# A change to a kernel

A Trainium2 kernel in Tile for eight cores. Each change is traced through the code before it is run; then its result is given, and at the end why.

## The inputs

From the reference program:

~~~python
kernel_name = 'mk_flamingo_gated_d1_seqx_r8_84c938'
~~~

The reference program's inputs, by name, type and shape, before any split over the cores:

~~~text
x: bfloat16 [32, 128, 128]
ctx_1024: bfloat16 [32, 128, 128]
g_xattn: bfloat16 [1]
g_ffn: bfloat16 [1]
L0_xattn_W_qkv: bfloat16 [128, 384]
L0_xattn_b_qkv: bfloat16 [384]
L0_xattn_W_out: bfloat16 [128, 128]
L0_xattn_b_out: bfloat16 [128]
L0_ffn_Wg: bfloat16 [128, 8]
L0_ffn_W1: bfloat16 [8, 128, 512]
L0_ffn_b1: bfloat16 [8, 512]
L0_ffn_W2: bfloat16 [8, 512, 128]
L0_ffn_b2: bfloat16 [8, 128]
~~~

## The kernel

This version passes the check below.

~~~python
import ml_dtypes
import numpy as np
import concourse.bass as bass
from concourse import mybir
from concourse.kernels.custom_comms.operand import get_peer_info
from concourse.libnrt import ArmIdentity
ALL = ("core_a", "core_b", "hbm")
F32, BF16, U32, I16, I32 = mybir.dt.float32, mybir.dt.bfloat16, mybir.dt.uint32, mybir.dt.int16, mybir.dt.int32
AF, OP, AX = mybir.ActivationFunctionType, mybir.AluOpType, mybir.AxisListType
NB = 4
H, HD = 16, 8
E, FF, CAP = 8, 512, 512
C = 128
C2 = 32
TINY, HUGE = 1e-25, 1e25
EPS = 1e-5
SCALE = HD ** -0.5
def input_shard_spec():
    return {"x": (ALL, None, None), "ctx_1024": (ALL, None, None)}
def host_consts():
    e = np.arange(8)
    bf = np.zeros((128, 132), np.float32)
    bf[:, :128] = np.eye(128)
    bf[np.arange(128), 128 + (np.arange(128) // 8) % 4] = 1.0
    tri = np.zeros((128, 392), np.float32)
    tok = np.array([2 * (p % 64) + p // 64 for p in range(128)])
    tri[:, 0:128] = E * (tok[:, None] < tok[None, :])
    tri[:, 128:256] = E
    tri[:, 256:384] = np.eye(128) - 1.0 / 128
    tri[0, 384:392] = e
    f = np.zeros((128, 18), np.float32)
    f[:, 0:8] = e
    f[:, 8:16] = np.arange(128)[:, None] * E + e
    for i in range(2):
        f[:, 16 + i] = (C + np.arange(128) % C2) * E + 4 * i + np.arange(128) // C2
    slots = (np.arange(C)[None, :] * E + e[:, None]).reshape(1, -1)
    return bf, tri, f, slots
def kernel(tc, ins, outs):
    nc = tc.nc
    out = outs[0]
    phys = {ArmIdentity(k, n=128).logical: ArmIdentity(k, n=128).pa for k in range(128)}
    bfc, tric, fc, slotc = host_consts()
    b16 = ml_dtypes.bfloat16
    c_bf = nc.inline_tensor(bfc.astype(b16))
    c_tri = nc.inline_tensor(tric.astype(b16))
    c_f = nc.inline_tensor(fc)
    c_idf = nc.inline_tensor(np.eye(128, dtype=np.float32))
    c_io = nc.inline_tensor(slotc.astype(np.int16))
    c_lt = nc.inline_tensor(np.tril(np.ones((8, 8), np.float32), -1))
    ET = mybir.EngineType
    with tc.sbuf_pool(name="sb", bufs=1) as sb, tc.sbuf_pool(name="wk", bufs=3) as wk, \
         tc.psum_pool(name="psO", bufs=1) as psO, tc.psum_pool(name="psM", bufs=2) as psM, tc.psum_pool(name="psA", bufs=4) as psA, \
         tc.manual_schedule(engines={ET.PE, ET.Activation, ET.DVE, ET.Pool}):
        T = lambda shape, dt, nm: sb.tile(shape, dt, name=nm)
        pm = lambda shape, dt: psM.tile(shape, dt, name="pm")
        po = lambda shape, dt: psO.tile(shape, dt, name="o")
        pl = lambda shape, dt: psO.tile(shape, dt, name="l")
        def mm(o, lhsT, rhs, start=True, stop=True):
            nc.tensor.matmul(o, lhsT=lhsT, rhs=rhs, start=start, stop=stop)
        ctx, x = T([128, NB, 128], BF16, "ctx"), T([128, NB, 136], BF16, "x")
        cb, tri = T([128, 132], BF16, "cb"), T([128, 392], BF16, "tri")
        wqkv, cf = T([128, 384], BF16, "wqkv"), T([128, 18], F32, "cf")
        bqkv, bout, brow = T([128, 3], BF16, "bqkv"), T([128, 1], BF16, "bout"), T([1, 128], BF16, "brow")
        g2, wout, wg = T([128, 2], BF16, "g2"), T([128, 128], BF16, "wout"), T([128, E], BF16, "wg")
        bb, crow = T([128, 128], BF16, "bb"), T([128, 136], BF16, "crow")
        idf, io = T([128, 128], F32, "idf"), T([128, E * C], I16, "io")
        lt = T([128, 8], F32, "lt")
        w1 = [T([128, 4, FF], BF16, f"w1_{i}") for i in range(2)]
        w2 = [T([128, 4, 4, 128], BF16, f"w2_{i}") for i in range(2)]
        epst, onet, wm = T([128, 1], F32, "epst"), T([128, 1], F32, "onet"), T([128, 512], BF16, "wm")
        va = T([128, NB, H, HD + 1], BF16, "va")
        nc.vector.memset(wm[:], 0.0)
        nc.vector.memset(epst[:], EPS)
        nc.vector.memset(onet[:], 1.0)
        nc.vector.memset(x[:, :, 128:136], 0.0)
        nc.vector.memset(crow[:], 0.0)
        nc.vector.memset(bb[:], 0.0)
        nc.vector.memset(va[:, :, :, HD:HD + 1], 1.0)
        xv = ins["x"].rearrange("b (m i) d -> i m b d", i=2)
        for i in range(2):
            nc.sync.dma_start(out=x[64 * i:64 * i + 64, :, 0:128], in_=xv[i])
        nc.gpsimd.dma_start(out=cb[:], in_=c_bf[:, :])
        nc.sync.dma_start(out=ctx[:], in_=ins["ctx_1024"].rearrange("b n d -> n b d"))
        nc.scalar.preload_act_table_set("natural_log_exp_and_others")
        nc.gpsimd.dma_start(out=g2[:, 0:1], in_=ins["g_xattn"].rearrange("(o g) -> o g", o=1).to_broadcast([128, 1]))
        nc.gpsimd.dma_start(out=brow[:], in_=ins["L0_xattn_b_out"].rearrange("(o p) -> o p", o=1))
        nc.sync.dma_start(out=wqkv[:], in_=ins["L0_xattn_W_qkv"][:, :])
        nc.gpsimd.dma_start(out=g2[:, 1:2], in_=ins["g_ffn"].rearrange("(o g) -> o g", o=1).to_broadcast([128, 1]))
        nc.sync.dma_start(out=bqkv[:], in_=ins["L0_xattn_b_qkv"].rearrange("(t p) -> p t", p=128))
        nc.sync.dma_start(out=wout[:], in_=ins["L0_xattn_W_out"][:, :])
        nc.sync.dma_start(out=tri[:], in_=c_tri[:, :])
        nc.sync.dma_start(out=wg[:], in_=ins["L0_ffn_Wg"][:, :])
        nc.sync.dma_start(out=bout[:], in_=ins["L0_xattn_b_out"].rearrange("(p o) -> p o", o=1))
        nc.sync.dma_start(out=cf[:], in_=c_f[:, :])
        nc.sync.dma_start(out=io[:], in_=c_io[:, :].to_broadcast([128, E * C]))
        nc.sync.dma_start(out=idf[:], in_=c_idf[:, :])
        nc.sync.dma_start(out=bb[0:32], in_=ins["L0_ffn_b1"].rearrange("e (j p) -> (e j) p", p=128))
        nc.sync.dma_start(out=bb[32:40], in_=ins["L0_ffn_b2"][:, :])
        for i in range(2):
            nc.sync.dma_start(out=w1[i][:], in_=ins["L0_ffn_W1"][4 * i:4 * i + 4].rearrange("e p f -> p e f"))
            nc.sync.dma_start(out=w2[i][:], in_=ins["L0_ffn_W2"][4 * i:4 * i + 4].rearrange("e (j p) h -> p e j h", p=128))
        pid = nc.sync.partition_id()
        nc.sync.dma_start(out=lt[:], in_=c_lt[bass.ds(pid, 1), :].to_broadcast([128, 8]))
        ident, cmask = cb[:, 0:128], cb[:, 128:132]
        ustrict, ones8, center = tri[:, 0:128], tri[:, 128:256], tri[:, 256:384]
        off_row = tri[:, 384:392]
        row = lambda k: ident[:, k:k + 1].to_broadcast([128, 128])
        iota8, pe8, pe2 = cf[:, 0:8], cf[:, 8:16], cf[:, 16:18]
        mv, rs = T([128, NB, 2], F32, "mv"), T([128, NB], F32, "rs")
        mv2, rs2 = T([128, NB, 2], F32, "mv2"), T([128, NB], F32, "rs2")
        xh, qT, qx = T([128, NB, 128], BF16, "xh"), T([128, NB, 128], BF16, "qT"), T([128, NB, 4, 128], BF16, "qx")
        bqkv_f, cmf, bqm = T([128, 3], F32, "bqkv_f"), T([128, 4], F32, "cmf"), T([128, 4], F32, "bqm")
        kT, ctxT = T([128, NB * 128], BF16, "kT"), T([128, NB * 128], BF16, "ctxT")
        xT = T([128, NB + 1, 128], BF16, "xT")
        x1 = T([128, NB, 136], F32, "x1")
        xh2 = T([128, NB, 128], BF16, "xh2")
        mx, mi = T([128, NB, 8], F32, "mx"), T([128, NB, 8], U32, "mi")
        oh, lgs = T([128, NB, E], BF16, "oh"), T([128, NB, E], F32, "lgs")
        sl = T([128, NB], F32, "sl")
        P = T([128, NB, E * C], BF16, "P")
        PT = T([128, E, NB * 128], BF16, "PT")
        nm, b1f = T([128, NB], F32, "nm"), T([128, 4 * E], F32, "b1f")
        recs, odd, odds = T([128, NB, H], F32, "recs"), T([128, NB * H], F32, "odd"), T([128, NB * H], BF16, "odds")
        def rstd(r, m, lo, hi):
            nc.scalar.activation(out=r[:, lo:hi], in_=m[:, lo:hi, 1], func=AF.Ln, bias=epst[:])
            nc.scalar.activation(out=r[:, lo:hi], in_=r[:, lo:hi], func=AF.Exp, scale=-0.5)
        def norm(eng, dst, src, m, r, b):
            eng.tensor_scalar(out=dst, in0=src, scalar1=m[:, b, 0:1], scalar2=r[:, b:b + 1], op0=OP.subtract, op1=OP.mult)
        pa = lambda shape, dt: psA.tile(shape, dt, name="a")
        def filler(n, cols=256):
            w = pa([128, 512], F32)
            for _ in range(n):
                mm(w[:, 0:cols], wm[:, 0:128], wm[:, 0:cols])
        def kbias(lo, hi):
            nc.scalar.activation(out=kT[:, lo:hi], in_=kp[:, lo:hi], func=AF.Identity, bias=bqkv_f[:, 1:2])
        def mask_q(b, n):
            nc.gpsimd.tensor_tensor(out=qx[:, b, 0:n], in0=qT[:, b].unsqueeze(1).to_broadcast([128, n, 128]), in1=cmask[:, 0:n].unsqueeze(2).to_broadcast([128, n, 128]), op=OP.mult)
        pts, os_, ats, opls = {}, {}, {}, {}
        def scores(b, r):
            s = pa([128, 512], F32)
            mm(s[:], kT[32 * r:32 * r + 32, b * 128:(b + 1) * 128], qx[32 * r:32 * r + 32, b].rearrange("p c q -> p (c q)"))
            pt = wk.tile([128, 4, 128], BF16, name="pt", bufs=8)
            nc.scalar.activation(out=pt[:].rearrange("p h q -> p (h q)"), in_=s[:], func=AF.Exp, scale=SCALE)
            pts[b, r] = pt
        filler(9)
        qp0, ctp0, ctp1 = [pa([128, 128], F32) for _ in range(2)], pm([128, 128], BF16), pm([128, NB - 1, 128], BF16)
        kp = po([128, NB * 128], F32)
        xhT = T([128, NB, 128], BF16, "xhT")
        tg = T([128, 2], F32, "tg")
        woutl, boutg = T([128, 136], BF16, "woutl"), T([128, 1], BF16, "boutg")
        wgh, wgl = T([128, E], BF16, "wgh"), T([128, E], BF16, "wgl")
        def stats2(a, b):
            st = [wk.tile([128, 6], F32, name="st") for _ in range(2)]
            for k, c in enumerate((a, b)):
                nc.vector.bn_stats(out=st[k][:], in_=x[:, c, 0:128])
            for k, c in enumerate((a, b)):
                nc.vector.bn_aggr(out=mv[:, c], in_=st[k][:])
        nc.gpsimd.tensor_scalar(out=tg[:], in0=g2[:], scalar1=40.0, scalar2=2.0, op0=OP.min, op1=OP.mult)
        stats2(0, 1)
        rstd(rs, mv, 0, 2)
        nc.vector.tensor_copy(out=cmf[:], in_=cmask)
        stats2(2, 3)
        nc.tensor.transpose(ctp0[:], ctx[:, 0], ident)
        for b in range(1, NB):
            nc.tensor.transpose(ctp1[:, b - 1], ctx[:, b], ident)
        for b in range(2):
            norm(nc.vector, xh[:, b], x[:, b, 0:128], mv, rs, b)
        wtp = pl([128, NB, 128], BF16)
        for b in range(NB):
            nc.tensor.transpose(wtp[:, b], x[:, b, 0:128], ident)
        xtp = pa([128, 2, 128], BF16)
        nc.tensor.transpose(xtp[:, 0], xh[:, 0], ident)
        nc.scalar.activation(out=ctxT[:, 0:128], in_=ctp0[:], func=AF.Copy)
        nc.scalar.activation(out=tg[:], in_=tg[:], func=AF.Exp)
        nc.scalar.activation(out=rs[:, 2:4], in_=mv[:, 2:4, 1], func=AF.Ln, bias=epst[:])
        nc.scalar.activation(out=tg[:], in_=tg[:], func=AF.Ln, bias=onet[:])
        nc.scalar.activation(out=rs[:, 2:4], in_=rs[:, 2:4], func=AF.Exp, scale=-0.5)
        nc.scalar.activation(out=tg[:], in_=tg[:], func=AF.Exp, scale=-1.0)
        nc.scalar.activation(out=ctxT[:, 128:512], in_=ctp1[:].rearrange("p b n -> p (b n)"), func=AF.Copy)
        nc.tensor.transpose(xtp[:, 1], xh[:, 1], ident)
        nc.vector.tensor_copy(out=bqkv_f[:], in_=bqkv[:])
        nc.vector.tensor_scalar(out=bqm[:], in0=cmf[:], scalar1=bqkv_f[:, 0:1], scalar2=None, op0=OP.mult)
        mm(kp[:, 0:128], wqkv[:, 128:256], ctxT[:, 0:128])
        nc.vector.tensor_copy(out=xhT[:, 0], in_=xtp[:, 0])
        for i in range(2):
            mm(qp0[i][:], wqkv[:, 0:128], xhT[:, 0])
        kbias(0, 128)
        nc.vector.tensor_copy(out=xhT[:, 1], in_=xtp[:, 1])
        qp1 = pm([128, 128], F32)
        mm(qp1[:], wqkv[:, 0:128], xhT[:, 1])
        for c in (0, 2):
            nc.vector.tensor_scalar(out=qx[:, 0, c], in0=qp0[0][:], scalar1=bqkv_f[:, 0:1], scalar2=cmf[:, c:c + 1], op0=OP.add, op1=OP.mult)
        for c in (1, 3):
            nc.scalar.activation(out=qx[:, 0, c], in_=qp0[1][:], func=AF.Identity, bias=bqm[:, c:c + 1], scale=cmf[:, c:c + 1])
        vp = pa([128, NB, 128], F32)
        for b in range(NB):
            mm(vp[:, b], ctxT[:, b * 128:(b + 1) * 128], wqkv[:, 256:384])
        mm(kp[:, 128:512], wqkv[:, 128:256], ctxT[:, 128:512])
        norm(nc.gpsimd, xh[:, 2], x[:, 2, 0:128], mv, rs, 2)
        nc.scalar.activation(out=va[:, :, :, 0:HD], in_=vp[:].rearrange("p b (h d) -> p b h d", d=HD), func=AF.Copy)
        for r in range(4):
            scores(0, r)
        nc.gpsimd.tensor_scalar(out=tg[:], in0=tg[:], scalar1=-2.0, scalar2=1.0, op0=OP.mult, op1=OP.add)
        nc.gpsimd.tensor_scalar(out=crow[0:1, 0:128], in0=brow[:], scalar1=tg[0:1, 0:1], scalar2=None, op0=OP.mult)
        nc.gpsimd.tensor_scalar(out=boutg[:], in0=bout[:], scalar1=tg[:, 0:1], scalar2=None, op0=OP.mult)
        nc.gpsimd.tensor_scalar(out=woutl[:, 0:128], in0=wout[:], scalar1=tg[:, 0:1], scalar2=None, op0=OP.mult)
        def kbias_v(lo, hi):
            nc.vector.tensor_scalar(out=kT[:, lo:hi], in0=kp[:, lo:hi], scalar1=bqkv_f[:, 1:2], scalar2=None, op0=OP.add)
        def q_of(b, ps):
            nc.vector.tensor_scalar(out=qT[:, b], in0=ps, scalar1=bqkv_f[:, 0:1], scalar2=None, op0=OP.add)
        def mask_v(b, lo=0):
            for c in range(lo, 4):
                nc.vector.tensor_scalar(out=qx[:, b, c], in0=qT[:, b], scalar1=cmf[:, c:c + 1], scalar2=None, op0=OP.mult)
        q_of(1, qp1[:])
        mask_v(1)
        kbias_v(128, 256)
        def turn_x(b):
            xtp = pm([128, 128], BF16)
            nc.tensor.transpose(xtp[:], xh[:, b], ident)
            nc.vector.tensor_copy(out=xhT[:, b], in_=xtp[:])
        def q_rows(b):
            qp = pm([128, 128], F32)
            mm(qp[:], wqkv[:, 0:128], xhT[:, b])
            return qp
        norm(nc.vector, xh[:, 3], x[:, 3, 0:128], mv, rs, 3)
        turn_x(2)
        qp2 = q_rows(2)
        kbias_v(256, 512)
        q_of(2, qp2[:])
        mask_q(2, 2)
        mask_v(2, 2)
        scores(1, 0)
        scores(1, 1)
        turn_x(3)
        scores(1, 2)
        scores(1, 3)
        qp3 = q_rows(3)
        wgp, wotp = po([128, 16], F32), pm([128, 128], BF16)
        mm(wgp[:, 0:8], center, wg[:])
        nc.tensor.transpose(wotp[:], wout[:], ident)
        nc.vector.tensor_copy(out=xT[:, 1:NB + 1], in_=wtp[:])
        q_of(3, qp3[:])
        mask_q(3, 4)
        nc.vector.tensor_copy(out=wgh[:], in_=wgp[:, 0:8])
        nc.vector.tensor_copy(out=xT[:, 0], in_=wotp[:])
        nc.vector.tensor_tensor(out=wgl[:], in0=wgp[:, 0:8], in1=wgh[:], op=OP.subtract)
        def av(b, r, alloc=po):
            if r == 0:
                os_[b] = alloc([128, H, HD + 1], F32)
            for h in range(4 * r, 4 * r + 4):
                mm(os_[b][:, h], pts[b, r][:, h % 4], va[:, b, h])
        def recip(b):
            nc.vector.reciprocal(out=recs[:, b], in_=os_[b][:, :, HD])
        def soft(b):
            at = wk.tile([128, H, HD], BF16, name="at")
            nc.vector.tensor_tensor(out=at[:], in0=os_[b][:, :, 0:HD], in1=recs[:, b].unsqueeze(2).to_broadcast([128, H, HD]), op=OP.mult)
            ats[b] = at
        def turn(b):
            atp = pm([128, 128], BF16)
            nc.tensor.transpose(atp[:], ats[b][:].rearrange("p h d -> p (h d)"), ident)
            ats[b] = atp
        def turned(b, act=False):
            atT = wk.tile([128, 128], BF16, name="atT")
            if act:
                nc.scalar.activation(out=atT[:], in_=ats[b][:], func=AF.Identity, bias=bqkv_f[:, 2:3])
            else:
                nc.vector.tensor_scalar(out=atT[:], in0=ats[b][:], scalar1=bqkv_f[:, 2:3], scalar2=None, op0=OP.add)
            ats[b] = atT
        def proj(b, alloc=pl):
            opl = alloc([128, 136], F32)
            mm(opl[:], row(0), crow[:], stop=False)
            mm(opl[:], ident, x[:, b], start=False, stop=False)
            mm(opl[:, 128:136], xT[:, 1 + b], wgh[:], start=False, stop=False)
            mm(opl[:, 128:136], xT[:, 1 + b], wgl[:], start=False, stop=False)
            mm(opl[:], ats[b][:], woutl[:], start=False)
            opls[b] = opl
        def top(b):
            nc.vector.max(out=mx[:, b], in_=opls[b][:, 128:136])
        def top_at(b):
            nc.vector.max_index(out=mi[:, b], in_max=mx[:, b], in_values=opls[b][:, 128:136])
        def hot(b):
            nc.vector.tensor_tensor(out=oh[:, b], in0=iota8, in1=mi[:, b, 0:1].to_broadcast([128, E]), op=OP.is_equal)
        sts = {}
        def stat(b):
            sts[b] = wk.tile([128, 6], F32, name="st")
            nc.vector.bn_stats(out=sts[b][:], in_=opls[b][:, 0:128])
        def aggr(b):
            nc.vector.bn_aggr(out=mv2[:, b], in_=sts[b][:])
        def keep(b):
            nc.scalar.activation(out=x1[:, b], in_=opls[b][:], func=AF.Copy)
            nc.scalar.activation(out=nm[:, b:b + 1], in_=mv2[:, b, 0:1], func=AF.Copy, scale=-1.0)
            rstd(rs2, mv2, b, b + 1)
        def norm3(eng, b):
            eng.tensor_scalar(out=xh2[:, b], in0=x1[:, b, 0:128], scalar1=nm[:, b:b + 1], scalar2=rs2[:, b:b + 1], op0=OP.add, op1=OP.mult)
        def rank(b):
            pp = pm([128, E], F32)
            mm(pp[:], row(0), off_row, stop=False)
            for b2 in range(b):
                mm(pp[:], ones8, oh[:, b2], start=False, stop=False)
            mm(pp[:], ustrict, oh[:, b], start=False)
            return pp
        def place(b, pp):
            so = wk.tile([128, E], F32, name="so")
            nc.vector.tensor_tensor_reduce(out=so[:], in0=pp[:], in1=oh[:, b], scale=1.0, scalar=0.0, op0=OP.mult, op1=OP.add, accum_out=sl[:, b:b + 1])
        def spread(b, n=1):
            for i in range(n):
                w = slice(i * E * C // n, (i + 1) * E * C // n)
                nc.vector.tensor_scalar(out=P[:, b, w], in0=io[:, w], scalar1=sl[:, b:b + 1], scalar2=None, op0=OP.is_equal)
        def gather(b, xsp):
            for i in range(2):
                mm(xsp[i][:], xh2[:, b], P[:, b, i * 512:(i + 1) * 512], start=(b == 0), stop=(b == NB - 1))
        scores(2, 0)
        scores(2, 1)
        for r in range(4):
            av(0, r)
        scores(2, 2)
        scores(2, 3)
        wop = pm([128, 16], F32)
        mm(wop[:, 0:8], xT[:, 0], wgh[:], stop=False)
        mm(wop[:, 0:8], xT[:, 0], wgl[:], start=False)
        mm(wop[:, 8:16], boutg[:].to_broadcast([128, 128]), wgh[:])
        recip(0)
        soft(0)
        nc.vector.tensor_scalar(out=woutl[:, 128:136], in0=wop[:, 0:8], scalar1=tg[:, 0:1], scalar2=None, op0=OP.mult)
        nc.vector.tensor_copy(out=crow[0:1, 128:136], in_=wop[0:1, 8:16])
        turn(0)
        turned(0)
        scores(3, 0)
        scores(3, 1)
        for r in range(4):
            av(1, r)
        scores(3, 2)
        scores(3, 3)
        proj(0)
        recip(1)
        soft(1)
        turn(1)
        turned(1)
        for r in range(4):
            av(2, r, pa)
        top(0)
        top_at(0)
        hot(0)
        proj(1, po)
        for r in range(4):
            av(3, r, pa)
        recip(2)
        stat(0)
        soft(2)
        aggr(0)
        pp0 = rank(0)
        keep(0)
        norm3(nc.gpsimd, 0)
        turn(2)
        place(0, pp0)
        turned(2)
        recip(3)
        top(1)
        soft(3)
        top_at(1)
        spread(0)
        hot(1)
        stat(1)
        proj(2)
        turn(3)
        turned(3, act=True)
        pp1 = rank(1)
        top(2)
        aggr(1)
        keep(1)
        norm3(nc.gpsimd, 1)
        top_at(2)
        place(1, pp1)
        hot(2)
        spread(1)
        stat(2)
        xsp = [pa([128, 512], F32) for _ in range(2)]
        proj(3, pa)
        pp2 = rank(2)
        top(3)
        aggr(2)
        keep(2)
        norm3(nc.gpsimd, 2)
        nc.gpsimd.tensor_scalar(out=odd[:], in0=recs[:].rearrange("p b h -> p (b h)"), scalar1=TINY, scalar2=HUGE, op0=OP.max, op1=OP.min)
        nc.gpsimd.tensor_tensor(out=odd[:], in0=odd[:], in1=recs[:].rearrange("p b h -> p (b h)"), op=OP.subtract)
        nc.gpsimd.tensor_scalar(out=odds[:], in0=odd[:], scalar1=0.0, scalar2=1.0, op0=OP.is_equal, op1=OP.subtract)
        stat(3)
        top_at(3)
        place(2, pp2)
        hot(3)
        aggr(3)
        keep(3)
        gather(0, xsp)
        pp3 = rank(3)
        for _ in range(2):
            mm(xsp[1][:, 0:256], wm[:, 0:128], wm[:, 0:256], start=False, stop=False)
        spread(2)
        place(3, pp3)
        gather(1, xsp)
        spread(3, 2)
        norm3(nc.vector, 3)
        gather(2, xsp)
        cnt = T([128, E + 1], F32, "cnt")
        sink = T([128, NB * H], F32, "sink")
        def count(cp):
            mm(cp[:, E:], ones8, odds[:], stop=False)
            for b in range(NB):
                mm(cp[:, 0:E], ones8, oh[:, b], start=False, stop=(b == NB - 1))
            nc.scalar.activation(out=cnt[:, 0:E], in_=cp[:, 0:E], func=AF.Copy)
            nc.scalar.activation(out=sink[:], in_=cp[:, E:], func=AF.Copy, scale=-1.0, accum_out=cnt[:, E:E + 1])
        xs = [T([128, 4, C], BF16, f"xs{i}") for i in range(2)]
        slr = T([128, NB * 128], I16, "slr")
        def rows(xsp):
            nc.scalar.activation(out=xs[0][:].rearrange("p e s -> p (e s)"), in_=xsp[0][:], func=AF.Copy)
            nc.vector.tensor_copy(out=xs[1][:].rearrange("p e s -> p (e s)"), in_=xsp[1][:])
        slp_ = {}
        def slot_rows(step):
            if step == 0:
                slp_[0] = po([128, NB, 128], F32)
                for b in range(NB):
                    mm(slp_[0][:, b], sl[:, b:b + 1].to_broadcast([128, 128]), idf[:])
            else:
                nc.scalar.activation(out=slr[:], in_=slp_[0][:].rearrange("p b n -> p (b n)"), func=AF.Copy)
        gather(3, xsp)
        rows(xsp)
        btp = pm([128, 128], BF16)
        nc.tensor.transpose(btp[:], bb[:], ident)
        nc.scalar.activation(out=b1f[:], in_=btp[:, 0:32], func=AF.Copy)
        count(pl([128, E + NB * H], F32))
        alls = [T([128, 8, 2, 128], BF16, f"all{t}") for t in range(2)]
        cnts = [T([128, 8, E + 1], F32, f"cnts{i}") for i in range(2)]
        ys, most = T([128, E, 128], BF16, "ys"), T([128, 1], I32, "most")
        lm, gm = T([128, 1], F32, "lm"), T([128, 1], F32, "gm")
        fin = [T([128, 128], BF16, f"fin{t}") for t in range(NB)]
        gs, coef = T([128, NB], F32, "gs"), T([128, NB], F32, "coef")
        with tc.collective(replica_groups=[list(range(8))], shared_outs=[a[:] for a in cnts + alls], sems=4) as cc:
            def tell(i):
                inc = cc.remote_dma_broadcast_einops(cnts[i][:], cnt[:], remote_sem=cc.sems[3 * i], repeat="R p f -> S p R f")
                nc.gpsimd.tensor_tensor(out=lgs[:], in0=x1[:, :, 128:136], in1=mx[:, :, 0:1].to_broadcast([128, NB, E]), op=OP.subtract)
                nc.gpsimd.tensor_tensor(out=lgs[:], in0=lgs[:], in1=rs2[:].unsqueeze(2).to_broadcast([128, NB, E]), op=OP.mult)
                return inc
            inc = tell(0)
            hid_ = {}
            def up(e):
                z = pa([128, 4, C], F32)
                for j in range(4):
                    mm(z[:, j], w1[e // 4][:, e % 4, j * 128:(j + 1) * 128], xs[e // 4][:, e % 4], start=(j == 0), stop=(j == 3))
                hid_[e] = z
            def relu(e):
                z, hid = hid_[e], wk.tile([128, 4, C], BF16, name="hid", bufs=8)
                for j in range(4):
                    bias = b1f[:, 4 * e + j:4 * e + j + 1]
                    if e % 2:
                        nc.scalar.activation(out=hid[:, j], in_=z[:, j], func=AF.Relu, bias=bias)
                    else:
                        nc.vector.tensor_scalar(out=hid[:, j], in0=z[:, j], scalar1=bias, scalar2=0.0, op0=OP.add, op1=OP.max)
                hid_[e] = hid
            def down(p):
                y = pm([128, 2, 128], F32)
                for i in range(2):
                    e = 2 * p + i
                    mm(y[:, i], row(32 + e), bb[:], stop=False)
                    for j in range(4):
                        mm(y[:, i], hid_[e][:, j], w2[e // 4][:, e % 4, j], start=False, stop=(j == 3))
                nc.scalar.activation(out=ys[:, 2 * p:2 * p + 2], in_=y[:], func=AF.Copy)
            def unsort(p):
                for i in range(2):
                    e = 2 * p + i
                    for t in range(NB):
                        mm(u[:, t], PT[:, e, t * 128:(t + 1) * 128], ys[:, e], start=(e == 0 and t == 0), stop=False)
            def masks(eng, lo, hi):
                for e in range(lo, hi):
                    eng.tensor_scalar(out=PT[:, e], in0=slr[:], scalar1=pe8[:, e:e + 1], scalar2=None, op0=OP.is_equal)
            cw, base, pg = T([128, 8, E], F32, "cw"), T([128, E], F32, "base"), T([128, NB, E], F32, "pg")
            kp_ = T([128, NB], F32, "keep")
            def gate_a(i, inc):
                cc.wait_inc(cc.sems[3 * i], inc, acquire=[cnts[i][:]])
                nc.gpsimd.tensor_tensor(out=cw[:], in0=cnts[i][:, :, 0:E], in1=lt[:].unsqueeze(2).to_broadcast([128, 8, E]), op=OP.mult)
                nc.vector.reduce_sum(out=gs[:], in_=lgs[:], axis=AX.X)
                if i == 0:
                    nc.vector.reduce_max(out=lm[:], in_=cnt[:, 0:E], axis=AX.X)
                    nc.vector.reduce_max(out=gm[:], in_=cnts[0][:, :, E], axis=AX.X)
                nc.vector.reduce_sum(out=base[:], in_=cw[:].rearrange("p r e -> p e r"), axis=AX.X)
                nc.vector.reciprocal(out=gs[:], in_=gs[:])
                if i == 0:
                    nc.vector.scalar_tensor_tensor(out=most[:], in0=gm[:], scalar=1000.0, in1=lm[:], op0=OP.mult, op1=OP.add)
            def gate_b():
                nc.gpsimd.tensor_tensor(out=base[:], in0=base[:], in1=iota8, op=OP.subtract)
                nc.gpsimd.tensor_tensor(out=pg[:], in0=oh[:], in1=base[:].unsqueeze(1).to_broadcast([128, NB, E]), op=OP.mult)
                nc.vector.reduce_sum(out=kp_[:], in_=pg[:], axis=AX.X)
                nc.gpsimd.tensor_tensor(out=kp_[:], in0=kp_[:], in1=sl[:], op=OP.add)
                nc.gpsimd.tensor_scalar(out=kp_[:], in0=kp_[:], scalar1=float(E * CAP), scalar2=tg[:, 1:2], op0=OP.is_lt, op1=OP.mult)
                nc.gpsimd.tensor_tensor(out=coef[:], in0=kp_[:], in1=gs[:], op=OP.mult)
            for e in range(4):
                up(e)
            slot_rows(0)
            relu(0)
            relu(1)
            slot_rows(1)
            relu(2)
            relu(3)
            nc.scalar.activation(out=lgs[:], in_=lgs[:], func=AF.Exp)
            masks(nc.vector, 0, 2)
            down(0)
            up(4)
            relu(4)
            up(5)
            up(6)
            relu(5)
            down(1)
            masks(nc.vector, 2, 4)
            up(7)
            relu(6)
            relu(7)
            gate_a(0, inc)
            masks(nc.gpsimd, 6, 8)
            masks(nc.vector, 4, 6)
            gate_b()
            u = pl([128, NB, 128], F32)
            unsort(0)
            down(2)
            unsort(1)
            down(3)
            load = nc.values_load(most[0:1, 0:1], engines=(ET.PE, ET.DVE, ET.Activation, ET.Pool, ET.SP), min_val=0, max_val=2 ** 30, skip_runtime_bounds_check_because="only compared, never an address")
            outv = out.rearrange("(r T t) (m i) d -> T (t m) r (i d)", T=2, t=2, i=2)
            def finish():
                unsort(2)
                for t in range(NB):
                    for e in range(6, E):
                        mm(u[:, t], PT[:, e, t * 128:(t + 1) * 128], ys[:, e], start=False, stop=(e == E - 1 and t == NB - 1))
                for t in range(NB):
                    nc.vector.scalar_tensor_tensor(out=fin[t][:], in0=u[:, t], scalar=coef[:, t:t + 1], in1=x1[:, t, 0:128], op0=OP.mult, op1=OP.add)
                for t in range(NB):
                    for i in range(2):
                        o, f = alls[t // 2][64 * (t % 2):64 * (t % 2) + 64, 0, i], fin[t][64 * i:64 * i + 64]
                        if t < 2:
                            nc.scalar.activation(out=o, in_=f, func=AF.Copy)
                        else:
                            nc.vector.tensor_copy(out=o, in_=f)
                for arm in tc.SwitchCoreId([ET.Pool, ET.SP], n=128):
                    r = arm.logical % 8
                    if r:
                        peer = get_peer_info(arm.pa, phys[arm.logical - r])
                        for t in range(NB):
                            for i in range(2):
                                cc.remote_dma(alls[t // 2][64 * (t % 2):64 * (t % 2) + 64, r, i], fin[t][64 * i:64 * i + 64], remote_sem=cc.sems[1 + t // 2], pid=peer.peer_pid, routing_id=peer.peer_routing_id, dma_engine_mask=peer.peer_dma_mask)
                    else:
                        n = 4 * sum(bin(get_peer_info(phys[arm.logical + s], arm.pa).peer_dma_mask).count("1") for s in range(1, 8))
                        for h in range(2):
                            cc.wait_inc(cc.sems[1 + h], n, acquire=[alls[h][:]])
                            for g in range(2):
                                nc.sync.dma_start(out=outv[h][:, 4 * g:4 * g + 4], in_=alls[h][:, 4 * g:4 * g + 4].rearrange("p r i d -> p r (i d)"))
            def spare():
                slk = wk.tile([128, NB], F32, name="slk")
                nc.vector.tensor_scalar(out=slk[:], in0=sl[:], scalar1=float(-E * C), scalar2=None, op0=OP.add)
                xk = pa([128, 512], F32)
                for b in range(NB):
                    nc.vector.tensor_scalar(out=Pk[:, b, 0:E * C2].rearrange("p (e s) -> p e s", e=E), in0=io[:].rearrange("p (e s) -> p e s", e=E)[:, :, 0:C2], scalar1=slk[:, b:b + 1], scalar2=None, op0=OP.is_equal)
                    mm(xk[:, 0:E * C2], xh2[:, b], Pk[:, b, 0:E * C2], start=(b == 0), stop=(b == NB - 1))
                nc.scalar.activation(out=xsk[:, 0:2].rearrange("p e s -> p (e s)"), in_=xk[:, 0:E * C2], func=AF.Copy)
                xv2 = xsk[:, 0:2].rearrange("p e (f s) -> p (e f) s", s=C2)
                for i in range(2):
                    nc.vector.tensor_scalar(out=Pk[:, i, 512:1024], in0=slr[:], scalar1=pe2[:, i:i + 1], scalar2=None, op0=OP.is_equal)
                z = [pa([128, 512], F32) for _ in range(2)]
                for i in range(2):
                    mm(z[i][:].rearrange("p (k s) -> p k s", s=C2), bb[:], ident[:, 16 * i:16 * i + 16].unsqueeze(2).to_broadcast([128, 16, C2]), stop=False)
                    for e in range(4 * i, 4 * i + 4):
                        for j in range(4):
                            o = (e % 4 * 4 + j) * C2
                            mm(z[i][:, o:o + C2], w1[i][:, e % 4, j * 128:(j + 1) * 128], xv2[:, e], start=False, stop=(e % 4 == 3 and j == 3))
                hk = wk.tile([128, 2, 512], BF16, name="hk")
                nc.scalar.activation(out=hk[:, 0], in_=z[0][:], func=AF.Relu)
                nc.vector.tensor_scalar(out=hk[:, 1], in0=z[1][:], scalar1=0.0, scalar2=None, op0=OP.max)
                y, of = pm([128, 2, 128], F32), wk.tile([128, 2, 4, C2], BF16, name="of")
                nc.vector.tensor_copy(out=of[:].rearrange("p i e s -> p (i e) s"), in_=ident[:, 32:40].unsqueeze(2).to_broadcast([128, 8, C2]))
                for i in range(2):
                    mm(y[:, i], of[:, i].rearrange("p e s -> p (e s)"), bb[:], stop=False)
                    for e in range(4):
                        for j in range(4):
                            o = (e * 4 + j) * C2
                            mm(y[C2 * e:C2 * e + C2, i], hk[:, i, o:o + C2], w2[i][:, e, j], start=False, stop=(j == 3))
                yk = wk.tile([128, 2, 128], BF16, name="yk")
                nc.scalar.activation(out=yk[:], in_=y[:], func=AF.Copy)
                for i in range(2):
                    for t in range(NB):
                        mm(u[:, t], Pk[:, i, 512 + t * 128:640 + t * 128], yk[:, i], start=False, stop=False)
            def more(k):
                slk, pek = wk.tile([128, NB], F32, name="slk"), wk.tile([128, E], F32, name="pek")
                nc.vector.tensor_scalar(out=slk[:], in0=sl[:], scalar1=float(-k * E * C), scalar2=None, op0=OP.add)
                nc.vector.tensor_scalar(out=pek[:], in0=pe8, scalar1=float(k * E * C), scalar2=None, op0=OP.add)
                xk = [pa([128, 512], F32) for _ in range(2)]
                for b in range(NB):
                    nc.vector.tensor_scalar(out=Pk[:, b], in0=io[:], scalar1=slk[:, b:b + 1], scalar2=None, op0=OP.is_equal)
                    for i in range(2):
                        mm(xk[i][:], xh2[:, b], Pk[:, b, i * 512:(i + 1) * 512], start=(b == 0), stop=(b == NB - 1))
                for i in range(2):
                    nc.scalar.activation(out=xsk[:, 4 * i:4 * i + 4].rearrange("p e s -> p (e s)"), in_=xk[i][:], func=AF.Copy)
                for e in range(E):
                    z = pa([128, 512], F32)
                    mm(z[:].rearrange("p (j s) -> p j s", j=4), bb[:], ident[:, 4 * e:4 * e + 4].unsqueeze(2).to_broadcast([128, 4, C]), stop=False)
                    for j in range(4):
                        mm(z[:, j * C:(j + 1) * C], w1[e // 4][:, e % 4, j * 128:(j + 1) * 128], xsk[:, e], start=False, stop=(j == 3))
                    hk = wk.tile([128, 2, 512], BF16, name="hk")
                    nc.scalar.activation(out=hk[:, 0], in_=z[:], func=AF.Relu)
                    y = pm([128, 128], F32)
                    mm(y[:], row(32 + e), bb[:], stop=False)
                    for j in range(4):
                        mm(y[:], hk[:, 0, j * C:(j + 1) * C], w2[e // 4][:, e % 4, j], start=False, stop=(j == 3))
                    yk, pk = wk.tile([128, 2, 128], BF16, name="yk"), wk.tile([128, NB * 128], BF16, name="pk")
                    nc.scalar.activation(out=yk[:, 0], in_=y[:], func=AF.Copy)
                    nc.vector.tensor_scalar(out=pk[:], in0=slr[:], scalar1=pek[:, e:e + 1], scalar2=None, op0=OP.is_equal)
                    for t in range(NB):
                        mm(u[:, t], pk[:, t * 128:(t + 1) * 128], yk[:, 0], start=False, stop=False)
            def exact(b, r):
                s = pa([128, 4, 128], F32)
                for h in range(4):
                    mm(s[:, h], qx[32 * r:32 * r + 32, b, h], kT[32 * r:32 * r + 32, b * 128:(b + 1) * 128])
                m = wk.tile([128, 4], F32, name="m")
                nc.vector.reduce_max(out=m[:], in_=s[:], axis=AX.X)
                nc.vector.tensor_scalar(out=m[:], in0=m[:], scalar1=-SCALE, scalar2=None, op0=OP.mult)
                pq = wk.tile([128, 4, 128], BF16, name="pq")
                for h in range(4):
                    nc.scalar.activation(out=pq[:, h], in_=s[:, h], func=AF.Exp, bias=m[:, h:h + 1], scale=SCALE)
                pp = pa([128, 4, 128], BF16)
                for h in range(4):
                    nc.tensor.transpose(pp[:, h], pq[:, h], ident)
                pts[b, r] = wk.tile([128, 4, 128], BF16, name="ptx")
                nc.scalar.activation(out=pts[b, r][:], in_=pp[:], func=AF.Copy)
            def redo():
                for b in range(NB):
                    for r in range(4):
                        exact(b, r)
                        av(b, r, pm)
                    recip(b)
                    soft(b)
                    turn(b)
                    turned(b)
                    proj(b, pm)
                    top(b)
                    top_at(b)
                    hot(b)
                    stat(b)
                    aggr(b)
                    keep(b)
                    place(b, rank(b))
                    spread(b)
                    norm3(nc.vector, b)
                count(pm([128, E + NB * H], F32))
                inc2 = tell(1)
                xsp2 = [pa([128, 512], F32) for _ in range(2)]
                for b in range(NB):
                    gather(b, xsp2)
                rows(xsp2)
                slot_rows(0)
                slot_rows(1)
                nc.scalar.activation(out=lgs[:], in_=lgs[:], func=AF.Exp)
                masks(nc.vector, 0, E)
                mm(u[:].rearrange("p t h -> p (t h)"), wm[:, 0:128], wm[:], start=False)
                for p in range(E // 2):
                    for e in (2 * p, 2 * p + 1):
                        up(e)
                        relu(e)
                    down(p)
                    if p < 2:
                        unsort(p)
                gate_a(1, inc2)
                gate_b()
            Pk, xsk = T([128, NB, E * C], BF16, "Pk"), T([128, E, C], BF16, "xsk")
            with tc.If(load <= E * C) as fits:
                finish()
            with fits.Else():
                with tc.If(load <= E * (C + C2)) as close:
                    spare()
                with close.Else():
                    with tc.If(load > E * NB * 128):
                        redo()
                    for k in range(1, NB):
                        more(k)
                finish()
~~~

## The check

Each version is built for the chip and then run in the instruction-level simulator with its race detector on. The run must end, and the outputs must be finite and agree with the reference within bounds. A version can fail by a data race, a semaphore race, a deadlock, NaN or inf, wrong values, a read of memory that it has not written, or a refusal by the build. The simulator fills memory that was never written with NaN and refuses most reads of bytes that still belong to an earlier tile. Tile gives a tile its slot at its first write; tiles of one tag take their slots in the order in which the code first writes them, while other ready work may be reordered; a deadlock over slots is found when the kernel is built. The race detector takes semaphore waits and drains, with what follows from them, as order. Queue order serves between TensorE's matmuls and transposes, except in the row-tile case below; on another engine it does not order a compute instruction's write after an earlier compute instruction's read, whatever the distance. It also counts as data races, when nothing orders them, two engines on one PSUM bank and 32-partition quadrant, reads included; two matmuls from different row tiles of one tiling mode into one bank and quadrant; and two Pool instructions in which different Q7 cores both read or both write the same 16 partitions, the cores being counted from each operand's start partition. A wait on an engine's compute instruction covers its earlier compute instructions. Most reads of SBUF or PSUM bytes last written under another tensor's name are refused, padding included.

## Change 1, to the kernel above

~~~diff
--- before.py
+++ after.py
@@ -115,7 +115,7 @@
         x1 = T([128, NB, 136], F32, "x1")
         xh2 = T([128, NB, 128], BF16, "xh2")
         mx, mi = T([128, NB, 8], F32, "mx"), T([128, NB, 8], U32, "mi")
-        oh, lgs = T([128, NB, E], BF16, "oh"), T([128, NB, E], F32, "lgs")
+        oh = T([128, NB, E], BF16, "oh")
         sl = T([128, NB], F32, "sl")
         P = T([128, NB, E * C], BF16, "P")
         PT = T([128, E, NB * 128], BF16, "PT")
@@ -414,11 +414,12 @@
             nc.scalar.activation(out=xs[0][:].rearrange("p e s -> p (e s)"), in_=xsp[0][:], func=AF.Copy)
             nc.vector.tensor_copy(out=xs[1][:].rearrange("p e s -> p (e s)"), in_=xsp[1][:])
         slp_ = {}
-        def slot_rows(step):
+        def slot_rows(step, alloc=po):
             if step == 0:
-                slp_[0] = po([128, NB, 128], F32)
+                slp_[0] = alloc([128, NB, 128], F32)
                 for b in range(NB):
-                    mm(slp_[0][:, b], sl[:, b:b + 1].to_broadcast([128, 128]), idf[:])
+                    o = slp_[0][:, b // 2 * 2:b // 2 * 2 + 2, b % 2 * 64:b % 2 * 64 + 64]
+                    mm(o, sl[:, b:b + 1].to_broadcast([128, 128]), idf[:].rearrange("p (i m) -> p i m", i=2))
             else:
                 nc.scalar.activation(out=slr[:], in_=slp_[0][:].rearrange("p b n -> p (b n)"), func=AF.Copy)
         gather(3, xsp)
@@ -427,17 +428,34 @@
         nc.tensor.transpose(btp[:], bb[:], ident)
         nc.scalar.activation(out=b1f[:], in_=btp[:, 0:32], func=AF.Copy)
         count(pl([128, E + NB * H], F32))
+        pk, pkp, x1p = T([128, NB, 17], F32, "pk"), T([128, NB, 17], F32, "pkp"), T([128, NB, 128], F32, "x1p")
+        def pair_x1():
+            for i in range(2):
+                for k in range(2):
+                    nc.sync.dma_start(out=x1p[64 * k:64 * k + 64].rearrange("p (h i) d -> p i h d", i=2)[:, i], in_=x1[64 * i:64 * i + 64].rearrange("p (h k) d -> p k h d", k=2)[:, k, :, 0:128])
+        def pair_small():
+            ps = pm([128, NB, 17], F32)
+            for i in range(2):
+                for k in range(2):
+                    mm(ps[64 * k:64 * k + 64].rearrange("p (h i) d -> p i h d", i=2)[:, i], idf[64 * i:64 * i + 64, 64 * i:64 * i + 64], pk[64 * i:64 * i + 64].rearrange("p (h k) d -> p k h d", k=2)[:, k])
+            nc.scalar.activation(out=pkp[:], in_=ps[:], func=AF.Copy)
+            nc.scalar.activation(out=pkp[:, :, 0:E], in_=pkp[:, :, 0:E], func=AF.Exp)
+        pair_x1()
         alls = [T([128, 8, 2, 128], BF16, f"all{t}") for t in range(2)]
+        dummy = T([128, 8, 8], BF16, "dummy")
         cnts = [T([128, 8, E + 1], F32, f"cnts{i}") for i in range(2)]
         ys, most = T([128, E, 128], BF16, "ys"), T([128, 1], I32, "most")
         lm, gm = T([128, 1], F32, "lm"), T([128, 1], F32, "gm")
-        fin = [T([128, 128], BF16, f"fin{t}") for t in range(NB)]
+        fin = T([128, NB, 128], BF16, "fin")
         gs, coef = T([128, NB], F32, "gs"), T([128, NB], F32, "coef")
-        with tc.collective(replica_groups=[list(range(8))], shared_outs=[a[:] for a in cnts + alls], sems=4) as cc:
+        with tc.collective(replica_groups=[list(range(8))], shared_outs=[a[:] for a in cnts + alls + [dummy]], sems=4) as cc:
             def tell(i):
                 inc = cc.remote_dma_broadcast_einops(cnts[i][:], cnt[:], remote_sem=cc.sems[3 * i], repeat="R p f -> S p R f")
-                nc.gpsimd.tensor_tensor(out=lgs[:], in0=x1[:, :, 128:136], in1=mx[:, :, 0:1].to_broadcast([128, NB, E]), op=OP.subtract)
-                nc.gpsimd.tensor_tensor(out=lgs[:], in0=lgs[:], in1=rs2[:].unsqueeze(2).to_broadcast([128, NB, E]), op=OP.mult)
+                lgs = pk[:, :, 0:E]
+                nc.gpsimd.tensor_tensor(out=lgs, in0=x1[:, :, 128:136], in1=mx[:, :, 0:1].to_broadcast([128, NB, E]), op=OP.subtract)
+                nc.gpsimd.tensor_tensor(out=lgs, in0=lgs, in1=rs2[:].unsqueeze(2).to_broadcast([128, NB, E]), op=OP.mult)
+                nc.gpsimd.tensor_copy(out=pk[:, :, E:2 * E], in_=oh[:])
+                nc.gpsimd.tensor_copy(out=pk[:, :, 16], in_=sl[:])
                 return inc
             inc = tell(0)
             hid_ = {}
@@ -467,7 +485,7 @@
                 for i in range(2):
                     e = 2 * p + i
                     for t in range(NB):
-                        mm(u[:, t], PT[:, e, t * 128:(t + 1) * 128], ys[:, e], start=(e == 0 and t == 0), stop=False)
+                        mm(u[t // 2][:, t % 2], PT[:, e, t * 128:(t + 1) * 128], ys[:, e], start=(e == 0 and t % 2 == 0), stop=False)
             def masks(eng, lo, hi):
                 for e in range(lo, hi):
                     eng.tensor_scalar(out=PT[:, e], in0=slr[:], scalar1=pe8[:, e:e + 1], scalar2=None, op0=OP.is_equal)
@@ -476,19 +494,20 @@
             def gate_a(i, inc):
                 cc.wait_inc(cc.sems[3 * i], inc, acquire=[cnts[i][:]])
                 nc.gpsimd.tensor_tensor(out=cw[:], in0=cnts[i][:, :, 0:E], in1=lt[:].unsqueeze(2).to_broadcast([128, 8, E]), op=OP.mult)
-                nc.vector.reduce_sum(out=gs[:], in_=lgs[:], axis=AX.X)
                 if i == 0:
                     nc.vector.reduce_max(out=lm[:], in_=cnt[:, 0:E], axis=AX.X)
                     nc.vector.reduce_max(out=gm[:], in_=cnts[0][:, :, E], axis=AX.X)
                 nc.vector.reduce_sum(out=base[:], in_=cw[:].rearrange("p r e -> p e r"), axis=AX.X)
-                nc.vector.reciprocal(out=gs[:], in_=gs[:])
                 if i == 0:
                     nc.vector.scalar_tensor_tensor(out=most[:], in0=gm[:], scalar=1000.0, in1=lm[:], op0=OP.mult, op1=OP.add)
+            def gate_s():
+                nc.vector.reduce_sum(out=gs[:], in_=pkp[:, :, 0:E], axis=AX.X)
+                nc.vector.reciprocal(out=gs[:], in_=gs[:])
             def gate_b():
                 nc.gpsimd.tensor_tensor(out=base[:], in0=base[:], in1=iota8, op=OP.subtract)
-                nc.gpsimd.tensor_tensor(out=pg[:], in0=oh[:], in1=base[:].unsqueeze(1).to_broadcast([128, NB, E]), op=OP.mult)
+                nc.gpsimd.tensor_tensor(out=pg[:], in0=pkp[:, :, E:2 * E], in1=base[:].unsqueeze(1).to_broadcast([128, NB, E]), op=OP.mult)
                 nc.vector.reduce_sum(out=kp_[:], in_=pg[:], axis=AX.X)
-                nc.gpsimd.tensor_tensor(out=kp_[:], in0=kp_[:], in1=sl[:], op=OP.add)
+                nc.gpsimd.tensor_tensor(out=kp_[:], in0=kp_[:], in1=pkp[:, :, 16], op=OP.add)
                 nc.gpsimd.tensor_scalar(out=kp_[:], in0=kp_[:], scalar1=float(E * CAP), scalar2=tg[:, 1:2], op0=OP.is_lt, op1=OP.mult)
                 nc.gpsimd.tensor_tensor(out=coef[:], in0=kp_[:], in1=gs[:], op=OP.mult)
             for e in range(4):
@@ -499,7 +518,7 @@
             slot_rows(1)
             relu(2)
             relu(3)
-            nc.scalar.activation(out=lgs[:], in_=lgs[:], func=AF.Exp)
+            pair_small()
             masks(nc.vector, 0, 2)
             down(0)
             up(4)
@@ -512,11 +531,12 @@
             up(7)
             relu(6)
             relu(7)
+            gate_s()
             gate_a(0, inc)
             masks(nc.gpsimd, 6, 8)
             masks(nc.vector, 4, 6)
             gate_b()
-            u = pl([128, NB, 128], F32)
+            u = [pl([128, 2, 128], F32), po([128, 2, 128], F32)]
             unsort(0)
             down(2)
             unsort(1)
@@ -525,29 +545,27 @@
             outv = out.rearrange("(r T t) (m i) d -> T (t m) r (i d)", T=2, t=2, i=2)
             def finish():
                 unsort(2)
+                for h in range(2):
+                    for e in range(6, E):
+                        for i in range(2):
+                            t = 2 * h + i
+                            mm(u[h][:, i], PT[:, e, t * 128:(t + 1) * 128], ys[:, e], start=False, stop=(e == E - 1 and i == 1))
                 for t in range(NB):
-                    for e in range(6, E):
-                        mm(u[:, t], PT[:, e, t * 128:(t + 1) * 128], ys[:, e], start=False, stop=(e == E - 1 and t == NB - 1))
-                for t in range(NB):
-                    nc.vector.scalar_tensor_tensor(out=fin[t][:], in0=u[:, t], scalar=coef[:, t:t + 1], in1=x1[:, t, 0:128], op0=OP.mult, op1=OP.add)
-                for t in range(NB):
-                    for i in range(2):
-                        o, f = alls[t // 2][64 * (t % 2):64 * (t % 2) + 64, 0, i], fin[t][64 * i:64 * i + 64]
-                        if t < 2:
-                            nc.scalar.activation(out=o, in_=f, func=AF.Copy)
-                        else:
-                            nc.vector.tensor_copy(out=o, in_=f)
+                    nc.vector.scalar_tensor_tensor(out=fin[:, t], in0=u[t // 2][:, t % 2], scalar=coef[:, t:t + 1], in1=x1p[:, t], op0=OP.mult, op1=OP.add)
+                for h in range(2):
+                    nc.scalar.activation(out=alls[h][:, 0], in_=fin[:, 2 * h:2 * h + 2], func=AF.Copy)
                 for arm in tc.SwitchCoreId([ET.Pool, ET.SP], n=128):
                     r = arm.logical % 8
                     if r:
                         peer = get_peer_info(arm.pa, phys[arm.logical - r])
-                        for t in range(NB):
-                            for i in range(2):
-                                cc.remote_dma(alls[t // 2][64 * (t % 2):64 * (t % 2) + 64, r, i], fin[t][64 * i:64 * i + 64], remote_sem=cc.sems[1 + t // 2], pid=peer.peer_pid, routing_id=peer.peer_routing_id, dma_engine_mask=peer.peer_dma_mask)
+                        send = lambda o, i, sem: cc.remote_dma(o, i, remote_sem=sem, pid=peer.peer_pid, routing_id=peer.peer_routing_id, dma_engine_mask=peer.peer_dma_mask)
+                        send(dummy[:, r], ident[:, 0:8], cc.sems[1])
+                        for h in range(2):
+                            send(alls[h][:, r], fin[:, 2 * h:2 * h + 2], cc.sems[1 + h])
                     else:
-                        n = 4 * sum(bin(get_peer_info(phys[arm.logical + s], arm.pa).peer_dma_mask).count("1") for s in range(1, 8))
+                        n = sum(bin(get_peer_info(phys[arm.logical + s], arm.pa).peer_dma_mask).count("1") for s in range(1, 8))
                         for h in range(2):
-                            cc.wait_inc(cc.sems[1 + h], n, acquire=[alls[h][:]])
+                            cc.wait_inc(cc.sems[1 + h], n * (2 - h), acquire=[alls[h][:]])
                             for g in range(2):
                                 nc.sync.dma_start(out=outv[h][:, 4 * g:4 * g + 4], in_=alls[h][:, 4 * g:4 * g + 4].rearrange("p r i d -> p r (i d)"))
             def spare():
@@ -583,7 +601,7 @@
                 nc.scalar.activation(out=yk[:], in_=y[:], func=AF.Copy)
                 for i in range(2):
                     for t in range(NB):
-                        mm(u[:, t], Pk[:, i, 512 + t * 128:640 + t * 128], yk[:, i], start=False, stop=False)
+                        mm(u[t // 2][:, t % 2], Pk[:, i, 512 + t * 128:640 + t * 128], yk[:, i], start=False, stop=False)
             def more(k):
                 slk, pek = wk.tile([128, NB], F32, name="slk"), wk.tile([128, E], F32, name="pek")
                 nc.vector.tensor_scalar(out=slk[:], in0=sl[:], scalar1=float(-k * E * C), scalar2=None, op0=OP.add)
@@ -606,11 +624,11 @@
                     mm(y[:], row(32 + e), bb[:], stop=False)
                     for j in range(4):
                         mm(y[:], hk[:, 0, j * C:(j + 1) * C], w2[e // 4][:, e % 4, j], start=False, stop=(j == 3))
-                    yk, pk = wk.tile([128, 2, 128], BF16, name="yk"), wk.tile([128, NB * 128], BF16, name="pk")
+                    yk, pq = wk.tile([128, 2, 128], BF16, name="yk"), wk.tile([128, NB * 128], BF16, name="pk")
                     nc.scalar.activation(out=yk[:, 0], in_=y[:], func=AF.Copy)
-                    nc.vector.tensor_scalar(out=pk[:], in0=slr[:], scalar1=pek[:, e:e + 1], scalar2=None, op0=OP.is_equal)
+                    nc.vector.tensor_scalar(out=pq[:], in0=slr[:], scalar1=pek[:, e:e + 1], scalar2=None, op0=OP.is_equal)
                     for t in range(NB):
-                        mm(u[:, t], pk[:, t * 128:(t + 1) * 128], yk[:, 0], start=False, stop=False)
+                        mm(u[t // 2][:, t % 2], pq[:, t * 128:(t + 1) * 128], yk[:, 0], start=False, stop=False)
             def exact(b, r):
                 s = pa([128, 4, 128], F32)
                 for h in range(4):
@@ -646,16 +664,19 @@
                     spread(b)
                     norm3(nc.vector, b)
                 count(pm([128, E + NB * H], F32))
+                pair_x1()
                 inc2 = tell(1)
                 xsp2 = [pa([128, 512], F32) for _ in range(2)]
                 for b in range(NB):
                     gather(b, xsp2)
                 rows(xsp2)
-                slot_rows(0)
+                slot_rows(0, pm)
                 slot_rows(1)
-                nc.scalar.activation(out=lgs[:], in_=lgs[:], func=AF.Exp)
+                pair_small()
+                gate_s()
                 masks(nc.vector, 0, E)
-                mm(u[:].rearrange("p t h -> p (t h)"), wm[:, 0:128], wm[:], start=False)
+                for h in range(2):
+                    mm(u[h][:].rearrange("p t h -> p (t h)"), wm[:, 0:128], wm[:, 0:256], start=False)
                 for p in range(E // 2):
                     for e in (2 * p, 2 * p + 1):
                         up(e)
~~~

### Trace

**Step 1. The hunks in order.**
- `lgs` leaves the `oh` line; only `oh` stays.
- `slot_rows(step, alloc=po)` writes a strided view of `slp_[0]`, with `idf` viewed as `p i m`.
- New SBUF tiles `pk`, `pkp` and `x1p`. `pair_x1` issues four sync DMAs. `pair_small` issues four matmuls into one `pm` tile, then two ScalarE ops.
- `dummy` is new and joins `shared_outs`; `fin` becomes one [128, 4, 128] tile.
- `tell` writes `pk` in three column ranges on Pool.
- `unsort` indexes `u[t // 2][:, t % 2]`.
- `gate_a` is split; `gate_s` is new; `gate_b` reads `pkp`.
- The main stream replaces the `lgs` Exp with `pair_small()`, adds `gate_s()`, and makes `u` two tiles, one `pl` and one `po`.
- `finish` has new sends and semaphore counts; `spare` and `more` take the new `u` index; `more` renames its local to `pq`.
- `redo` gains `pair_x1`, `slot_rows(0, pm)`, `pair_small`, `gate_s`, and two zero matmuls.

**Step 2. Does `slot_rows` give the layout that the masks need?**
`o = slp_[0][:, b // 2 * 2:b // 2 * 2 + 2, b % 2 * 64:b % 2 * 64 + 64]`.
For b=0 the output is [:, 0:2, 0:64]; for b=1 it is [:, 0:2, 64:128]; for b=3 it is [:, 2:4, 64:128].
With b=2h+k, the moving column 64i+m lands at [2h+i, 64k+m] and holds sl[64i+m, 2h+k].
Each matmul has `start=True`, which clears the bits of the bank and not its data. Nothing accumulates there, and the four column sets are disjoint. K is 128 in all four, so there is one row tile. The layout is consistent.

**Step 3. `pair_x1`.**
The output is `x1p[64k+m, 2h+i]` and the input is `x1[64i+m, 2h+k, 0:128]`. Both sides keep the partitions in dim 0, with shape [64, 2, 128] on each. That is the same permutation as in step 2.
The four output blocks (k, i) cover all 128 partitions and all four columns, so `x1p` is wholly written. The source comes from `keep(0..3)`, traced earlier, and Tile places those semaphores.

**Step 4. `pk` before its read.**
`tell` writes columns 0:8 (`lgs`), 8:16 (`oh`) and 16 (`sl`): 17 of 17. `tell(0)` is traced before the first `pair_small()`. The Pool operands are all in SBUF and start at partition 0, so each Q7 core stays on its own 16 partitions. No unwritten byte is read here.

**Step 5. `pair_small` on TensorE.**
The loop is `for i in range(2): for k in range(2): mm(ps[64 * k:64 * k + 64]..., idf[64 * i:64 * i + 64, 64 * i:64 * i + 64], pk[64 * i:64 * i + 64]...)`.
`ps = pm([128, NB, 17], F32)` takes 68 fp32, or 272 bytes per partition, inside one bank.

| Trip | lhsT/rhs partitions | Row tile | Output partitions | Quadrants |
|---|---|---|---|---|
| i=0,k=0 | 0–63 | 0 | 0–63 | 0, 1 |
| i=0,k=1 | 0–63 | 0 | 64–127 | 2, 3 |
| i=1,k=0 | 64–127 | 64 | 0–63 | 0, 1 |
| i=1,k=1 | 64–127 | 64 | 64–127 | 2, 3 |

K=64 and M=64 in every trip, so the tiling mode is the same. The Trainium skill's TensorE page takes the row position from where `lhsT`/`rhs` start in SBUF and the column position from where the output starts in PSUM.

Question: are trips 1 and 3 ordered? They write one bank and quadrants 0 and 1, from row tiles 0 and 64. The columns differ: for i=0 they are b=0 and 2, for i=1 they are b=1 and 3. The conflict, however, goes by bank and quadrant, not by address.
The Trainium skill's PSUM page says that different row tiles cannot access the same bank at once, that software must order them, and that two such writes into one bank and quadrant raise the collision.
Between trips 1 and 3 stands only trip 2, on the same TensorE queue. No line in the loop makes TensorE wait on trip 1: no read of `ps` by another engine comes before the last trip, as `nc.scalar.activation(out=pkp[:], in_=ps[:], ...)` follows all four.
Tile gives two TensorE instructions queue order only, and the check does not accept queue order across row tiles. Trips 2 and 4 conflict in the same way on quadrants 2 and 3. The finding is an unordered PSUM write pair, on every run, because `pair_small()` is on the main path.

**Step 6. Do earlier matmuls with K<128 show the contrast?**
`scores` uses row tiles 32r, yet each r takes its own `pa` tile, so row tiles never share a bank. `exact` fills one tile from a single r. In `spare` the split is over output partitions with K=128. None of them puts two row tiles into one bank, so nothing in them excuses step 5.

**Step 7. Values of the pairing.**
ps[64k+m, 2h+i] = pk[64i+m, 2h+k], through a 64×64 identity. It matches `x1p` and the masks, so `coef[:, t]` fits `x1p[:, t]`. If the race were absent, the numbers would be right.

**Step 8. `u` in two banks.**
`start=(e == 0 and t % 2 == 0)`: t=0 clears bank `pl`, t=2 clears bank `po`; t=1 and t=3 overwrite where the bits are clear. Later e add.
The `po` slot was held by `slp_[0]`, whose last reader is `slot_rows(1)`, traced before `unsort(0)`. The `pl` slot was held by `count`, whose reads come earlier. No slot cycle appears. In `redo`, `slot_rows(0, pm)` avoids the `po` slot that `u[1]` still holds.

**Step 9. The sends.**
Before, one semaphore had four DMAs per peer, hence the factor 4. Now `sems[1]` gets `dummy` and `alls[0]`, two per peer; `sems[2]` gets one. The wait is `n * (2 - h)`: 2n for h=0, n for h=1. The counts agree and each wait needs the full total.
`dummy` is never read, and its source `ident[:, 0:8]` is written by the `cb` load. For the data, `alls[h][64k+m, r, i]` receives x1-row 64i+m of batch 2h+k, which is what `outv` expects.

**Step 10. Remaining reads.**
`lgs` at file level has no reader left: `tell` has its own local and `gate_s` reads `pkp[:, :, 0:E]`. In `more`, `pq` replaces the local `pk`, and the outer `pk` is untouched.
SBUF growth is small: `x1p` 2 KiB, `pk` and `pkp` 272 bytes each, `dummy` 128 bytes, less `lgs`.

**Step 11. Weighing.**
One fault stands: the row-tile pair in `pair_small` writes the same bank and quadrants with only queue order between them. It lies on the main path, independent of schedule, and comes before the collective's waits. Layouts, slots and semaphore totals close. The forecast is a data race reported on the `ps` tile.

Verdict before the run: it fails with a data race (chance of passing: 9 in 100).

### Result

The version failed with a data race.

~~~text
concourse.bass_interp.WorkerRaceCondition: Worker process crashed during simulation: 1 (exit code 1), 2 (exit code 1), 3 (exit code 1), 4 (exit code 1), 6 (exit code 1)
Worker 1 raised bass_rust.PsumBankConflict: PSUM bank conflict (core 0): PE WRITE(pm_692) and the earlier PE WRITE(pm_692) both use PSUM bank 3, partitions 0-31, and nothing orders them: the earlier instruction is PE instruction #379 and engine PE is only synchronized with PE instructions through #342. PSUM collision: two Tensor Engine matmuls from different row tiles (stationary operands at SBUF partitions 0 and 64, tiling mode 64x64) write the same PSUM bank quadrant (partitions 0-63 and 0-63) without ordering. The PE array runs different row tiles of one tiling mode concurrently; on trn2 th [cut]
Prior Instruction I-693 :  PE Matmult wait:S[Pool_88]>=18 out=[dt.float32@pm_692_set:[[68, 64], [34, 2], [1, 17]]] in=[dt.float32@pk_615_set:[[68, 64], [34, 2], [1, 17]], dt.float32@idf_131_set:[[128, 64], [1, 64]]] start_tensor_calc=True stop_tensor_calc=True tile_size=(64, 64) tile_position=(0, 0)  layer=timed_kernel
Current Instruction I-695 :  PE Matmult out=[dt.float32@pm_692_set+17:[[68, 64], [34, 2], [1, 17]]] in=[dt.float32@pk_615_set+4352:[[68, 64], [34, 2], [1, 17]], dt.float32@idf_131_set+8256:[[128, 64], [1, 64]]] start_tensor_calc=True stop_tensor_calc=True tile_size=(64, 64) tile_position=(64, 0)  layer=timed_kernel
Prior Instruction Traceback:
File "kernel.py", line 521, in kernel
pair_small()
File "kernel.py", line 440, in pair_small
mm(ps[64 * k:64 * k + 64].rearrange("p (h i) d -> p i h d", i=2)[:, i], idf[64 * i:64 * i + 64, 64 * i:64 * i + 64], pk[64 * i:64 * i + 64].rearrange("p (h k) d -> p k h d", k=2)[:, k])
File "kernel.py", line 59, in mm
nc.tensor.matmul(o, lhsT=lhsT, rhs=rhs,
~~~

## Trying a fix

Step 5 found this: its trips 1 and 3 are I-693 and I-695, at tile positions (0, 0) and (64, 0), both in bank 3 of pm_692. Contracting over all 128 partitions puts all four matmuls in one row tile, where queue order serves.

~~~diff
--- before.py
+++ after.py
@@ -438,5 +438,5 @@
             for i in range(2):
                 for k in range(2):
-                    mm(ps[64 * k:64 * k + 64].rearrange("p (h i) d -> p i h d", i=2)[:, i], idf[64 * i:64 * i + 64, 64 * i:64 * i + 64], pk[64 * i:64 * i + 64].rearrange("p (h k) d -> p k h d", k=2)[:, k])
+                    mm(ps[64 * k:64 * k + 64].rearrange("p (h i) d -> p i h d", i=2)[:, i], idf[:, 64 * i:64 * i + 64], pk[:].rearrange("p (h k) d -> p k h d", k=2)[:, k])
             nc.scalar.activation(out=pkp[:], in_=ps[:], func=AF.Copy)
             nc.scalar.activation(out=pkp[:, :, 0:E], in_=pkp[:, :, 0:E], func=AF.Exp)
~~~

All four matmuls now start at SBUF partition 0 with K=128, so only column positions 0 and 64 remain, on separate quadrants. Columns 64i to 64i+63 of idf still select pk[64i+m]; the other rows add zero, and pk is wholly written. No tile or byte is added. The remaining risk is a second fault hidden behind this early stop, in the sends, the dummy or the two u banks; their counts and slots close on a recount. Chance of passing: 82 in 100.

The patched version passed the check.

The pass confirms that the row-tile pair was the fault the check met, and that the sends, `dummy` and the two `u` banks hid nothing the simulator reports; the patched version was not run on a chip. The patch cures the fault, adds no wait, and keeps the whole change. It gives up only the overlap between row tiles. Whether the run took the `redo` arm, which also calls `pair_small`, is not shown.

## Why change 1 failed

The rule comes from the PSUM page of the Trainium skill and from the message: different row tiles of one tiling mode may not write one bank and quadrant unordered, even on disjoint columns. Before the change `oh`, `sl` and `lgs` were read in place, with no matmul to pair them, and `slot_rows` contracted over all 128 partitions.

A chip would be harmed: that page measured error 1004 for such writes from 4 fp32 columns up, and each matmul here writes 34.

The trace in hindsight. The forecast was right, and by the real cause. Step 5 decided it.

Step 6 gives a wrong reason: "each r takes its own `pa` tile, so row tiles never share a bank". `psA` has `bufs=4`, and sixteen `scores` tiles pass through those slots, so a tile of its own is not a bank of its own. What orders successive tenants is the slot's release after the ScalarE `Exp` has read the old one. The step was a contrast and did not carry the verdict.

The patched version keeps the layouts of steps 2, 3 and 7, the `u` banks of step 8 and the send counts of step 9, so its pass settles those doubts for the simulator on the path that the run took.

To carry over. When a change adds matmuls whose operands are partition slices, list for each the start partition and partition count of the operands and the bank and quadrants of the output. Two matmuls from different row tiles of one tiling mode that write one bank and quadrant need more than queue order between them, even on disjoint columns. Where nothing gives that order, put them in one row tile, as the patch does, or give each row tile its own bank.
